# A change to a kernel

A Trainium2 kernel in raw Bass. Each change is traced through the code before it is run; then its result is given, and at the end why.

## The inputs

From the reference program:

~~~python
kernel_name = 'mk_conv_preact_d1_conv_nchw384_r2_6287c4'
_drawn_inputs = setup_inputs
def setup_inputs(seed: int=0):
    np.random.seed(seed)
    _w = jnp.asarray
    def _rec_inputs():
        import jax
        import jax.numpy as jnp
        _gk = jax.random.key(seed)
        x = -0.0001538 + 1 * jax.random.normal(jax.random.fold_in(_gk, 1), (16, 192, 32, 32), jnp.float32)
        return x
    x = _rec_inputs()
    def _L0_conv_setup():
        import jax, jax.numpy as jnp
        import numpy as np
        DIM = 192
        DIM_HEAD = 32
        NUM_HEAD = DIM // DIM_HEAD
        SCALE = DIM_HEAD ** (-0.5)
        key = jax.random.key(seed)
        k1, k2, k3, k4 = jax.random.split(key, 4)
        x = jax.random.normal(k1, (16, DIM, 32, 32), dtype=jnp.float32)
        qkv_w = jax.random.normal(k2, (3 * DIM, DIM), dtype=jnp.float32) * DIM ** (-0.5)
        proj_w = jax.random.normal(k3, (DIM, DIM), dtype=jnp.float32) * DIM ** (-0.5)
        proj_b = jax.random.normal(k4, (DIM,), dtype=jnp.float32) * 0.01
        return {'x': x, 'qkv_w': qkv_w, 'proj_w': proj_w, 'proj_b': proj_b}
    _L0_conv_all = _L0_conv_setup()
    _L0_conv_in = {k: v for k, v in _L0_conv_all.items() if k in ('qkv_w', 'proj_w', 'proj_b')}
    del _L0_conv_all
    return {'x': x, 'L0_conv_qkv_w': _L0_conv_in['qkv_w'], 'L0_conv_proj_w': _L0_conv_in['proj_w'], 'L0_conv_proj_b': _L0_conv_in['proj_b']}
def setup_inputs(seed=0):
    import zlib
    import numpy as np
    out = dict(_drawn_inputs(seed))
    spreads = {}
    factors = {'L0_conv_proj_b': 6.007}
    for name, (base, spread) in spreads.items():
        noise = np.random.default_rng([zlib.crc32(name.encode()), seed]).standard_normal(out[name].shape)
        drawn = base * np.exp(spread * noise) if base else spread * noise
        out[name] = jnp.asarray(drawn.astype(out[name].dtype))
    for name, factor in factors.items():
        out[name] = (out[name] * factor).astype(out[name].dtype)
    return out
~~~

## The kernel

This version passes the check below.

~~~python
from contextlib import ExitStack
from math import sqrt
import numpy as np
import concourse.bass as bass
from concourse import mybir
F32 = mybir.dt.float32
F16 = mybir.dt.float16
ALU = mybir.AluOpType
ACT = mybir.ActivationFunctionType
AX_X = mybir.AxisListType.X
BATCH = 16
C = 192
H = W = 32
N = H * W
HEADS = 6
D = C // HEADS
GROUPS = 32
GROUP = C // GROUPS
EPS = 1e-5
SCALE = D ** -0.5
P = 128
HALF = 512
HALVES = N // HALF
TILES = N // P
PAIRS = HEADS // 2
SLOTS = PAIRS * TILES
CB = C - P
SCORE_UNITS = 4
SCORE_BANKS = 2
MAX_BANKS = 3
MAX_UNITS = SCORE_UNITS * SLOTS // MAX_BANKS
RING = 4
PAIR_RING = 4
OM = C // 2
STACK = 3 * D
SHIFTED = STACK + 2
SHIFT = 2.0 ** 15
LIMIT = 8192.0
XHAT_MAX = sqrt(GROUP * N)
PROJ_LIMIT = 64.0
LEAD = 12
SHIFT_SLOTS = {5: 1, 13: 2, 21: 0}
STATS_AT = ((20, 1), (20, 3), (21, 1), (21, 3))
AGGREGATE_AT = (22, 2)
MEAN_SLOT, VAR_SLOT = 0, 2
XHAT_AT = ((4, 1), (4, 3), (6, 1), (6, 3), (7, 1), (7, 3), (8, 3), (9, 3))
XLO_SLOTS = (8, 10)
QK_FIRST_SLOTS = (12, 13, 14, 15, 16, 17)
QK_SECOND_SLOTS = (17, 19, 22)
V_SECOND_SLOTS = (14, 15, 18, 20)
V_SLOTS = (8, 10, 11, 22)
QK_SLOTS = (12, 16, 19)
QK_LATE_SLOTS = (3, 4, 6)
PROJ_SLOTS = (14, 15, 18, 20)
STACK_SLOTS = {7: 0, 9: 1, 11: 2}
LOAD_SLOT = 10
HEADS_TAKEN = TILES
SUMS_TAKEN = TILES + 5
SUMS_SPREAD = TILES + 6
INVERTED = TILES + 7
INV_SPREAD = TILES + 8
DIVIDED = TILES + 9
MOVED = (23, 20, 20)
QUAD = 4
QUAD_ADDED = QUAD + 2
QUAD_COUNTED = QUAD + 5
COUNT_UNIT, HEADS_UNIT, SUMS_UNIT = 3, 2, 3
STATS = 9
XHAT = 8
LO = 2
MOVE = 16
ATTN_MOVES = 4
STACK_MOVES = 6
class Step:
    def __init__(self, b, at, extras):
        self.b = b
        self.parity = at % 2
        self.attend = 0 <= at < BATCH
        self.follow = 0 <= at + 1 < BATCH
        self.project_in = 0 <= at + 2 < BATCH
        self.take_stats = 0 <= at + 3 < BATCH
        self.tail = 0 <= at - 1 < BATCH
        self.qk_slots = {-2: QK_FIRST_SLOTS, -1: QK_SECOND_SLOTS}.get(at, QK_SLOTS)
        self.v_slots = V_SECOND_SLOTS if at == -1 else V_SLOTS
        self.late = at >= 0 and self.follow
        self.extras = extras
    def extra(self, s):
        if s in SHIFT_SLOTS and (self.follow if SHIFT_SLOTS[s] == 0 else self.attend):
            return "shift", SHIFT_SLOTS[s]
        if self.project_in and s in (MEAN_SLOT, VAR_SLOT):
            return ("mean", 0) if s == MEAN_SLOT else ("var", 0)
        if self.follow and s in self.v_slots:
            return "v", self.v_slots.index(s)
        if self.project_in and s in self.qk_slots:
            return "qk", self.qk_slots.index(s)
        if self.late and s in QK_LATE_SLOTS:
            return "qk", len(QK_SLOTS) + QK_LATE_SLOTS.index(s)
        if self.tail and s in PROJ_SLOTS:
            return "proj", PROJ_SLOTS.index(s)
        return None
    def maxed(self, s):
        if s < SLOTS - LEAD:
            return (self.b, self.parity, s + LEAD) if self.attend else None
        return (self.b + 1, 1 - self.parity, s + LEAD - SLOTS) if self.follow else None
    def shifted(self, pair):
        return (self.b + 1, 1 - self.parity) if pair == 0 else (self.b, self.parity)
    def made(self, i):
        return (self.b + 2, self.parity) if i < len(self.qk_slots) else (self.b + 1, 1 - self.parity)
    def ordinal(self, slot):
        return self.extras + sum(self.extra(s) is not None for s in range(slot))
    def due(self, s, offset, every):
        at = s - offset
        if at % every == 0 and at >= 0 and self.attend:
            return [(self.b, self.parity, at // every)]
        if at % every == 0 and -SLOTS <= at < 0 and self.tail:
            return [(self.b - 1, 1 - self.parity, (at + SLOTS) // every)]
        return []
    def moved(self, s):
        return [x for p in range(PAIRS) for x in self.due(s, MOVED[p], TILES) if x[2] == p]
SPREAD = 4 * HALF // P
SETUP = 19
LOOP_FIRST, LOOP_END = 1, 13
def run_steps(eng, step):
    extras = 0
    for at in range(-3, LOOP_FIRST):
        st = Step(at, at, extras)
        step(st)
        extras = st.ordinal(SLOTS)
    per = Step(LOOP_FIRST, LOOP_FIRST, 0).ordinal(SLOTS)
    with eng.Fori(0, (LOOP_END - LOOP_FIRST) // 2) as i:
        for k in range(2):
            step(Step(2 * i + (LOOP_FIRST + k), LOOP_FIRST + k, 2 * per * i + (extras + per * k)))
    extras += per * (LOOP_END - LOOP_FIRST)
    for at in range(LOOP_END, BATCH + 1):
        st = Step(at, at, extras)
        step(st)
        extras = st.ordinal(SLOTS)
def due(count):
    return not isinstance(count, int) or count > 0
def group_norm_attention(nc, x, qkv_wT, proj_wT, proj_b, group_mean, identity, out):
    with ExitStack() as ctx:
        def sb(name, shape, dt):
            return ctx.enter_context(nc.sbuf_tensor(name, shape, dt))
        def psum(name, shape):
            return ctx.enter_context(nc.psum_tensor(name, shape, F32))
        def sem(name):
            return ctx.enter_context(nc.semaphore(name))
        scores_ps = psum("scores_ps", [P, SCORE_BANKS, HALF])
        max_ps = psum("max_ps", [P, MAX_BANKS, HALF])
        extra_ps = psum("extra_ps", [P, HALF])
        heads_ps = psum("heads_ps", [P, HALF])
        sums_ps = psum("sums_ps", [P, HALF])
        q_stack = sb("q_stack", [P, 2, HEADS, N], F16)
        k_stack = sb("k_stack", [P, 2, HEADS, N], F16)
        v_sb = sb("v_sb", [P, 2, TILES, C], F32)
        probs = sb("probs", [P, 2, RING, N], F32)
        prob_pairs = sb("prob_pairs", [P, 2, PAIR_RING, N], F32)
        xhat_a_hi = sb("xhat_a_hi", [P, 2, N], F16)
        xhat_a_lo = sb("xhat_a_lo", [P, 2, N], F16)
        xhat_b = sb("xhat_b", [P, 2, N], F16)
        xhat = sb("xhat", [P, 2, N], F32)
        x_sb = sb("x_sb", [P, 2, N], F32)
        qk_hi = sb("qk_hi", [P, 3, N], F16)
        qk_lo = sb("qk_lo", [P, 3, N], F16)
        heads_sb = sb("heads_sb", [P, 2, HALF], F32)
        sums_sb = sb("sums_sb", [P, HALF], F32)
        sums_spread = sb("sums_spread", [P, SPREAD], F32)
        inv_spread = sb("inv_spread", [P, SPREAD], F32)
        inv_rows = nc.dram_tensor("inv_rows", (4, HALF), F32, kind="Internal").ap()
        inv_sb = sb("inv_sb", [P, HALF], F32)
        heads_out = sb("heads_out", [P, HALF], F32)
        heads_hi = sb("heads_hi", [P, HALF], F16)
        heads_lo = sb("heads_lo", [P, HALF], F16)
        attn_a_hi = sb("attn_a_hi", [P, N], F16)
        attn_a_lo = sb("attn_a_lo", [P, N], F16)
        attn_b = sb("attn_b", [P, N], F16)
        x_res = sb("x_res", [OM, 2, N], F32)
        projected = sb("projected", [OM, 2, HALF], F32)
        w_f32 = prob_pairs[:, 0, 0:2, 0:3 * C]
        wp_f32 = prob_pairs[:, 0, 2:4, 0:C]
        w_abs = prob_pairs[:, 1, 0:2, 0:3 * C]
        wp_abs = prob_pairs[:, 1, 2:4, 0:C]
        w_hi = sb("w_hi", [P, 2, 3 * C], F16)
        w_lo = sb("w_lo", [P, 2, 3 * C], F16)
        wp_hi = sb("wp_hi", [P, 2, C], F16)
        wp_lo = sb("wp_lo", [P, 2, C], F16)
        bias = sb("bias", [OM, 2], F32)
        mean_a = sb("mean_a", [P, 2, P], F32)
        mean_b = sb("mean_b", [CB, 2, P], F32)
        ident = sb("ident", [P, P], F32)
        ones = sb("ones", [P, P], F32)
        l1_max = sb("l1_max", [P, 4], F32)
        unscale = sb("unscale", [P, 4], F32)
        rescale = sb("rescale", [P, 4], F32)
        proj_unscale = sb("proj_unscale", [P, 1], F32)
        exp_scale = sb("exp_scale", [P, 1], F32)
        half_stats = sb("half_stats", [P, 2, HALVES, 6], F32)
        chan_stats = sb("chan_stats", [P, 2, 2], F32)
        neg_mu = sb("neg_mu", [P, 2], F32)
        mu_off = sb("mu_off", [P, 2], F32)
        mu_off2 = sb("mu_off2", [P, 2], F32)
        chan_var = sb("chan_var", [P, 2], F32)
        var_eps = sb("var_eps", [P, 2], F32)
        minus_half = sb("minus_half", [P, 2], F32)
        rstd = sb("rstd", [P, 2], F32)
        neg_mu_rstd = sb("neg_mu_rstd", [P, 2], F32)
        half_max = sb("half_max", [P, 2, TILES, HALVES], F32)
        neg_max = sb("neg_max", [P, 2 * TILES], F32)
        shift_rows = sb("shift_rows", [2 * TILES, 2, P], F16)
        const_loaded = sem("const_loaded")
        setup = sem("setup")
        l1_ready = sem("l1_ready")
        shift_set = sem("shift_set")
        x_loaded = sem("x_loaded")
        stats_step = sem("stats_step")
        halves_seen = sem("halves_seen")
        rstd_step = sem("rstd_step")
        xhat_ready = sem("xhat_ready")
        xlo_ready = sem("xlo_ready")
        max_filled = [sem(f"max_filled{i}") for i in range(MAX_BANKS)]
        max_read = [sem(f"max_read{i}") for i in range(MAX_BANKS)]
        extra_filled = sem("extra_filled")
        extra_freed = sem("extra_freed")
        qk_hi_ready = sem("qk_hi_ready")
        stacked = [sem(f"stacked{p}") for p in range(PAIRS)]
        neg_max_ready = sem("neg_max_ready")
        shift_step = sem("shift_step")
        shift_moved = sem("shift_moved")
        scores_ready = sem("scores_ready")
        probs_ready = sem("probs_ready")
        pairs_added = sem("pairs_added")
        heads_done = sem("heads_done")
        sums_done = sem("sums_done")
        quads_added = sem("quads_added")
        heads_taken = sem("heads_taken")
        sums_taken = sem("sums_taken")
        sums_spread_out = sem("sums_spread_out")
        inverted = sem("inverted")
        inv_gathered = sem("inv_gathered")
        inv_broadcast = sem("inv_broadcast")
        divided = sem("divided")
        heads_hi_ready = sem("heads_hi_ready")
        heads_lo_ready = sem("heads_lo_ready")
        proj_taken = sem("proj_taken")
        residual_added = sem("residual_added")
        attn_moved = sem("attn_moved")
        res_loaded = sem("res_loaded")
        y_stored = sem("y_stored")
        block = ctx.enter_context(nc.Block())
        @block.sync
        def _(sp):
            sp.dma_start(w_f32[:, 0, :], qkv_wT[0:P, :]).then_inc(const_loaded, MOVE)
            for r in range(2):
                sp.dma_start(w_f32[CB * r:CB * (r + 1), 1, :], qkv_wT[P:C, :]).then_inc(const_loaded, MOVE)
            sp.dma_start(wp_f32[:, 0, :], proj_wT[0:P, :]).then_inc(const_loaded, MOVE)
            for r in range(2):
                sp.dma_start(wp_f32[CB * r:CB * (r + 1), 1, :], proj_wT[P:C, :]).then_inc(const_loaded, MOVE)
            sp.dma_start(bias[:, :], proj_b).then_inc(const_loaded, MOVE)
            sp.dma_start(ident[:, :], identity).then_inc(const_loaded, MOVE)
            sp.dma_start(mean_a[:, 0, :], group_mean[0:P, 0:P]).then_inc(const_loaded, MOVE)
            sp.dma_start(mean_b[:, 0, :], group_mean[P:C, 0:P]).then_inc(const_loaded, MOVE)
            for r in range(2):
                to = slice(CB * r, CB * (r + 1))
                sp.dma_start(mean_a[:, 1, to], group_mean[0:P, P:C]).then_inc(const_loaded, MOVE)
                sp.dma_start(mean_b[:, 1, to], group_mean[P:C, P:C]).then_inc(const_loaded, MOVE)
            def load_x(j):
                sp.dma_start(x_sb[:, 0, :], x[j, 0:P, :]).then_inc(x_loaded, MOVE)
                for r in range(2):
                    sp.dma_start(x_sb[CB * r:CB * (r + 1), 1, :], x[j, P:C, :]).then_inc(x_loaded, MOVE)
            load_x(0)
            sp.sem_inc(y_stored, MOVE)
            def stack_pair(par, p):
                for stack, row, parts in ((q_stack, 2 * D * p, (qk_hi, qk_lo, qk_hi)),
                                          (k_stack, C + 2 * D * p, (qk_hi, qk_hi, qk_lo))):
                    for n, part in enumerate(parts):
                        sp.dma_start(stack[D * n:D * (n + 1), par, 2 * p:2 * p + 2, :],
                                     part[row % P:row % P + 2 * D, row // P, :]).then_inc(stacked[p], MOVE)
            def step(st):
                b = st.b
                for s in range(SLOTS):
                    if s == QK_FIRST_SLOTS[-1] + 1 and not st.follow and st.project_in:
                        sp.wait_ge(extra_freed, st.ordinal(s))
                        for p in range(PAIRS):
                            stack_pair(st.parity, p)
                    if s in STACK_SLOTS and st.late:
                        sp.wait_ge(extra_freed, st.ordinal(QK_LATE_SLOTS[-1]) + 1)
                        stack_pair(1 - st.parity, STACK_SLOTS[s])
                    if s > 0 and st.extra(s - 1) is not None and st.extra(s - 1)[0] == "shift":
                        p = st.extra(s - 1)[1]
                        j, par = st.shifted(p)
                        sp.wait_ge(shift_step, 2 * (PAIRS * j + p + 1))
                        for part in range(2):
                            sp.dma_start(q_stack[STACK + part:STACK + part + 1, par, 2 * p:2 * p + 2, :],
                                         shift_rows[:, part, :]).then_inc(shift_moved, MOVE)
                    for j, par, p in st.due(s, SUMS_SPREAD, TILES):
                        k = PAIRS * j + p
                        sp.wait_ge(sums_taken, k + 1)
                        sp.dma_start(sums_spread[:, :], sums_sb[0:P:D, :]
                                     ).then_inc(sums_spread_out, MOVE)
                    for j, par, p in st.due(s, INV_SPREAD, TILES):
                        k = PAIRS * j + p
                        sp.wait_ge(inverted, k + 1)
                        sp.dma_start(inv_rows[:, :].rearrange("g (q n) -> (g q) n", n=SPREAD),
                                     inv_spread[:, :]).then_inc(inv_gathered, MOVE)
                        sp.wait_ge(inv_gathered, MOVE * (k + 1))
                        sp.dma_start(inv_sb[:, :], inv_rows[:, :].unsqueeze(1).broadcast_to([4, D, HALF])
                                     ).then_inc(inv_broadcast, MOVE)
                    for j, par, p in st.moved(s):
                        if p == 0 and st.tail:
                            sp.wait_ge(residual_added, 4 * b)
                        else:
                            sp.wait_ge(heads_lo_ready, PAIRS * j + p + 1)
                        for half in range(HALVES):
                            n, rows = slice(HALF * half, HALF * (half + 1)), slice(2 * D * half, 2 * D * (half + 1))
                            for lo, (to, row) in enumerate((((attn_a_hi, 0), (attn_a_lo, 0)),
                                                            ((attn_a_hi, 2 * D), (attn_a_lo, 2 * D)),
                                                            ((attn_b, 0), (attn_b, 2 * D)))[p]):
                                sp.dma_start(to[row:row + 2 * D, n],
                                             (heads_hi, heads_lo)[lo][rows, :]).then_inc(attn_moved, MOVE)
                    if s == 4 and st.tail:
                        sp.wait_ge(y_stored, MOVE * b)
                        sp.dma_start(x_res[:, :, :],
                                     x[b - 1, :, :].rearrange("(t p) n -> p t n", p=OM)).then_inc(res_loaded, MOVE)
                    if s == LOAD_SLOT and st.project_in and not (isinstance(b, int) and b + 3 >= BATCH):
                        sp.wait_ge(xhat_ready, XHAT * (b + 3))
                        load_x(b + 3)
                    if s == SLOTS - 1 and st.tail:
                        sp.wait_ge(residual_added, 4 * b)
                        sp.dma_start(out[b - 1, :, :].rearrange("(t p) n -> p t n", p=OM),
                                     x_res[:, :, :]).then_inc(y_stored, MOVE)
            run_steps(sp, step)
            sp.wait_ge(y_stored, MOVE * (BATCH + 1))
        @block.tensor
        def _(pe):
            pe.wait_ge(setup, 5)
            for i in range(4):
                ps = extra_ps[:, 0:C] if i == 3 else (scores_ps[:, i, 0:C] if i < 2 else max_ps[:, 0, 0:C])
                w = (wp_abs[:, :, :] if i == 3 else w_abs[:, :, C * i:C * (i + 1)])
                pe.matmul(ps, ones[:, :], w[:, 0, :], start=True, stop=False)
                last = pe.matmul(ps, ones[0:CB, :], w[0:CB, 1, :], start=False, stop=True)
            last.then_inc(l1_ready, 1)
            def row_max(st, s, u):
                j, par, s = st.maxed(s)
                p, tile = divmod(s, TILES)
                a, half = divmod(u, 2)
                h = 2 * p + a
                turn, bank = divmod(SCORE_UNITS * s + u, MAX_BANKS)
                g = MAX_UNITS * j + turn
                if tile == 0 and u == 0:
                    pe.wait_ge(stacked[p], MOVE * STACK_MOVES * (j + 1))
                if due(g):
                    pe.wait_ge(max_read[bank], g)
                pe.matmul(max_ps[:, bank, :], q_stack[0:STACK, par, h, P * tile:P * (tile + 1)],
                          k_stack[0:STACK, par, h, HALF * half:HALF * (half + 1)],
                          start=True, stop=True).then_inc(max_filled[bank], 1)
            def fill(st, s, part):
                kind, i = st.extra(s)
                g = st.ordinal(s)
                if part == 0 and due(g):
                    pe.wait_ge(extra_freed, g)
                last = None
                if kind == "shift" and part == 0:
                    pe.wait_ge(neg_max_ready, PAIRS * st.shifted(i)[0] + i + 1)
                    last = pe.transpose(extra_ps[0:2 * TILES, 0:P], neg_max[:, :], ident[:, :])
                elif kind in ("mean", "var") and part == 0:
                    pe.wait_ge(stats_step, STATS * (st.b + 2) + (6 if kind == "mean" else 9))
                    for t in range(2):
                        per_chan = (chan_stats[:, 0, 0:1], chan_stats[0:CB, 1, 0:1]) if kind == "mean" else \
                            (chan_var[:, 0:1], chan_var[0:CB, 1:2])
                        pe.matmul(extra_ps[:, t:t + 1], mean_a[:, t, :], per_chan[0], start=True, stop=False)
                        last = pe.matmul(extra_ps[:, t:t + 1], mean_b[:, t, :], per_chan[1],
                                         start=False, stop=True)
                elif kind == "qk":
                    t, half = divmod(i, 2)
                    j, par = st.made(i)
                    if i == 0 and part == 0:
                        pe.wait_ge(xlo_ready, LO * (j + 1))
                    o, n = slice(P * t, P * (t + 1)), slice(HALF * half, HALF * (half + 1))
                    last = product(part, extra_ps[:, :], w_hi[:, :, o], w_lo[:, :, o], xhat_a_hi[:, par, n],
                                   xhat_a_lo[:, par, n], xhat_b[:, par, n])
                elif kind == "v":
                    par, o = 1 - st.parity, slice(2 * C, 3 * C)
                    n = slice(P * (2 * i + part), P * (2 * i + part + 1))
                    to = extra_ps[:, C * part:C * (part + 1)]
                    pe.matmul(to, xhat_a_hi[:, par, n], w_hi[:, 0, o], start=True, stop=False)
                    pe.matmul(to, xhat_a_hi[:, par, n], w_lo[:, 0, o], start=False, stop=False)
                    pe.matmul(to, xhat_a_lo[:, par, n], w_hi[:, 0, o], start=False, stop=False)
                    pe.matmul(to, xhat_b[:, par, n], w_hi[:, 1, o], start=False, stop=False)
                    second = pe.matmul(to, xhat_b[0:CB, par, n], w_lo[0:CB, 1, o], start=False, stop=True)
                    last = second if part == 1 else None
                elif kind == "proj":
                    t, half = divmod(i, 2)
                    if i == 0 and part == 0:
                        pe.wait_ge(attn_moved, MOVE * ATTN_MOVES * PAIRS * st.b)
                    o, n = slice(OM * t, OM * (t + 1)), slice(HALF * half, HALF * (half + 1))
                    last = product(part, extra_ps[0:OM, :], wp_hi[:, :, o], wp_lo[:, :, o], attn_a_hi[:, n],
                                   attn_a_lo[:, n], attn_b[:, n])
                if last is not None:
                    last.then_inc(extra_filled, 1)
            def product(part, to, hi, lo, a_hi, a_lo, b):
                if part == 0:
                    pe.matmul(to, hi[:, 0, :], a_hi, start=True, stop=False)
                    pe.matmul(to, lo[:, 0, :], a_hi, start=False, stop=False)
                    pe.matmul(to, hi[:, 0, :], a_lo, start=False, stop=False)
                    return None
                pe.matmul(to, hi[:, 1, :], b, start=False, stop=False)
                return pe.matmul(to, lo[0:CB, 1, :], b[0:CB, :], start=False, stop=True)
            def score(st, s, u):
                p, tile = divmod(s, TILES)
                a, half = divmod(u, 2)
                h, g = 2 * p + a, SCORE_UNITS * (SLOTS * st.b + s) + u
                if tile == 0 and u == 0:
                    pe.wait_ge(shift_moved, MOVE * 2 * (PAIRS * st.b + p + 1))
                if due(g - SCORE_BANKS + 1):
                    pe.wait_ge(probs_ready, g - SCORE_BANKS + 1)
                pe.matmul(scores_ps[:, u_bank(s, u), :],
                          k_stack[0:SHIFTED, st.parity, h, P * tile:P * (tile + 1)],
                          q_stack[0:SHIFTED, st.parity, h, HALF * half:HALF * (half + 1)],
                          start=True, stop=True).then_inc(scores_ready, 1)
            def weigh(b, par, s):
                p, tile = divmod(s, TILES)
                pe.wait_ge(probs_ready, SCORE_UNITS * (SLOTS * b + s + 1))
                if tile == 0 and due(PAIRS * b + p):
                    pe.wait_ge(heads_taken, PAIRS * b + p)
                for half in range(HALVES):
                    for a in range(2):
                        at, h = D * (2 * half + a), 2 * p + a
                        last = pe.matmul(heads_ps[at:at + D, :],
                                         v_sb[:, par, tile, D * h:D * (h + 1)],
                                         probs[:, a, s % RING, HALF * half:HALF * (half + 1)],
                                         start=(tile == 0), stop=(tile == TILES - 1))
                last.then_inc(heads_done, 1)
            def count(b, q):
                p, first = divmod(q, 2)
                pe.wait_ge(quads_added, 4 * (SLOTS // QUAD * b + q + 1))
                if first == 0 and due(PAIRS * b + p):
                    pe.wait_ge(sums_taken, PAIRS * b + p)
                for half in range(HALVES):
                    for a in range(2):
                        at = D * (2 * half + a)
                        last = pe.matmul(sums_ps[at:at + D, :], ones[:, 0:D],
                                         prob_pairs[:, a, (2 * q + 1) % PAIR_RING, HALF * half:HALF * (half + 1)],
                                         start=(first == 0), stop=(first == 1))
                last.then_inc(sums_done, 1)
            pe.wait_ge(setup, SETUP)
            pe.wait_ge(shift_set, 1)
            def step(st):
                for s in range(SLOTS):
                    for u in range(SCORE_UNITS):
                        if st.attend:
                            score(st, s, u)
                        if u == 1:
                            if s == 0 and st.tail:
                                weigh(st.b - 1, 1 - st.parity, SLOTS - 1)
                            elif s > 0 and st.attend:
                                weigh(st.b, st.parity, s - 1)
                        if u >= 2 and st.extra(s) is not None:
                            fill(st, s, u - 2)
                        if u == COUNT_UNIT:
                            for j, par, q in st.due(s, QUAD_COUNTED, QUAD):
                                count(j, q)
                        if st.maxed(s) is not None:
                            row_max(st, s, u)
            run_steps(pe, step)
        @block.scalar
        def _(act):
            def take(st, s):
                kind, i = s > 0 and st.extra(s - 1) or (None, 0)
                if kind in ("qk", "v", "proj"):
                    g = st.ordinal(s - 1)
                    act.wait_ge(extra_filled, g + 1)
                if kind == "qk":
                    t, half = divmod(i, 2)
                    if i == 0 and due(st.b + 2):
                        for p in range(PAIRS):
                            act.wait_ge(stacked[p], MOVE * STACK_MOVES * (st.b + 2))
                    nc.scalar.copy(qk_hi[:, t, HALF * half:HALF * (half + 1)],
                                   extra_ps[:, :]).then_inc(qk_hi_ready, 1)
                elif kind == "v":
                    nc.scalar.copy(v_sb[:, 1 - st.parity, 2 * i:2 * i + 2, :].rearrange("p t c -> p (t c)"),
                                   extra_ps[:, 0:2 * C]).then_inc(extra_freed, 1)
                elif kind == "proj":
                    if i >= 2:
                        act.wait_ge(residual_added, 4 * (st.b - 1) + i - 1)
                    elif i == 0:
                        act.wait_ge(res_loaded, MOVE * st.b)
                    nc.scalar.activation(projected[:, i % 2, :], extra_ps[0:OM, :], ACT.Identity,
                                         bias=bias[:, i // 2:i // 2 + 1], scale=proj_unscale[0:OM, 0:1]
                                         ).then_inc(extra_freed, 1)
            def split_heads(st, s):
                for j, par, p in st.due(s, DIVIDED + 1, TILES):
                    k = PAIRS * j + p
                    act.wait_ge(divided, k + 1)
                    if due(k):
                        act.wait_ge(attn_moved, MOVE * ATTN_MOVES * k)
                    nc.scalar.copy(heads_hi[:, :], heads_out[:, :]).then_inc(heads_hi_ready, 1)
            def normalise(st, k):
                t, hi, half = k // 4, k // 2 % 2, k % 2
                if k == 0:
                    act.wait_ge(rstd_step, 2 * (st.b + 3))
                    if due(st.b + 2):
                        act.wait_ge(xlo_ready, LO * (st.b + 2))
                n = slice(HALF * half, HALF * (half + 1))
                to = (xhat[:, t, n], (xhat_a_hi, xhat_b)[t][:, st.parity, n])[hi]
                nc.scalar.activation(to, x_sb[:, t, n], ACT.Identity, bias=neg_mu_rstd[:, t:t + 1],
                                     scale=rstd[:, t:t + 1]).then_inc(xhat_ready, 1)
            def copy_heads(st, s):
                for j, par, p in st.due(s, HEADS_TAKEN, TILES):
                    k = PAIRS * j + p
                    act.wait_ge(heads_done, TILES * (k + 1))
                    if due(k - 1):
                        act.wait_ge(divided, k - 1)
                    nc.scalar.copy(heads_sb[:, (par + p) % 2, :], heads_ps[:, :]).then_inc(heads_taken, 1)
            def copy_sums(st, s):
                for j, par, p in st.due(s, SUMS_TAKEN, TILES):
                    k = PAIRS * j + p
                    act.wait_ge(sums_done, 2 * (k + 1))
                    if due(k):
                        act.wait_ge(sums_spread_out, MOVE * k)
                    nc.scalar.copy(sums_sb[:, :], sums_ps[:, :]).then_inc(sums_taken, 1)
            def between(st, s, u):
                if u == 1:
                    split_heads(st, s)
                if st.project_in and (s, u) in XHAT_AT:
                    normalise(st, XHAT_AT.index((s, u)))
                if u == HEADS_UNIT:
                    copy_heads(st, s)
                if u == SUMS_UNIT:
                    copy_sums(st, s)
            def step(st):
                for s in range(SLOTS):
                    take(st, s)
                    if st.attend:
                        for u in range(SCORE_UNITS):
                            a, half = divmod(u, 2)
                            g = SCORE_UNITS * (SLOTS * st.b + s) + u
                            if u == 0 and due(SLOTS * st.b + s - RING + 1):
                                act.wait_ge(heads_done, SLOTS * st.b + s - RING + 1)
                                act.wait_ge(pairs_added, 2 * (SLOTS // 2 * st.b + (s - RING) // 2 + 1))
                            act.wait_ge(scores_ready, g + 1)
                            nc.scalar.activation(probs[:, a, s % RING, HALF * half:HALF * (half + 1)],
                                                 scores_ps[:, u_bank(s, u), :], ACT.Exp,
                                                 scale=exp_scale[:, 0:1]).then_inc(probs_ready, 1)
                            between(st, s, u)
                    else:
                        for u in range(SCORE_UNITS):
                            between(st, s, u)
            run_steps(act, step)
        @block.gpsimd
        def _(pool):
            nc.gpsimd.memset(k_stack[STACK:SHIFTED, :, :, :], SHIFT).then_inc(shift_set, 1)
            def step(st):
                for s in range(SLOTS):
                    if st.project_in and s == VAR_SLOT:
                        pool.wait_ge(extra_freed, st.ordinal(s) + 1)
                        nc.gpsimd.tensor_tensor(rstd[:, :], var_eps[:, :], minus_half[:, :],
                                                ALU.pow).then_inc(rstd_step, 1)
                        pool.wait_ge(rstd_step, 2 * (st.b + 2) + 1)
                        nc.gpsimd.tensor_tensor(neg_mu_rstd[:, :], neg_mu[:, :], rstd[:, :],
                                                ALU.mult).then_inc(rstd_step, 1)
                    if st.project_in and s == XLO_SLOTS[0]:
                        pool.wait_ge(xhat_ready, XHAT * (st.b + 2) + XHAT // 2)
                        nc.gpsimd.tensor_tensor(xhat_a_lo[:, st.parity, :], xhat[:, 0, :],
                                                xhat_a_hi[:, st.parity, :], ALU.subtract).then_inc(xlo_ready, 1)
                    if st.project_in and s == XLO_SLOTS[1]:
                        pool.wait_ge(xhat_ready, XHAT * (st.b + 3))
                        if st.attend:
                            pool.wait_ge(pairs_added, 2 * (SLOTS // 2 * st.b + s // 2))
                        else:
                            pool.wait_ge(xlo_ready, 2 * (st.b + 2) + 1)
                        nc.gpsimd.tensor_tensor(xhat_b[CB:P, st.parity, :], xhat[CB:P, 1, :],
                                                xhat_b[CB:P, st.parity, :], ALU.subtract).then_inc(xlo_ready, 1)
                        pool.wait_ge(xlo_ready, 2 * (st.b + 3))
                    for j, par, p in st.due(s, DIVIDED, TILES):
                        k = PAIRS * j + p
                        pool.wait_ge(inv_broadcast, MOVE * (k + 1))
                        if due(k):
                            pool.wait_ge(heads_lo_ready, k)
                        nc.gpsimd.tensor_tensor(heads_out[:, :], heads_sb[:, (par + p) % 2, :], inv_sb[:, :],
                                                ALU.mult).then_inc(divided, 1)
                    for j, par, p in st.due(s, DIVIDED + 2, TILES):
                        k = PAIRS * j + p
                        pool.wait_ge(heads_hi_ready, k + 1)
                        nc.gpsimd.tensor_tensor(heads_lo[:, :], heads_out[:, :], heads_hi[:, :],
                                                ALU.subtract).then_inc(heads_lo_ready, 1)
                    if st.tail and s - 1 in PROJ_SLOTS:
                        i = PROJ_SLOTS.index(s - 1)
                        t, half = divmod(i, 2)
                        pool.wait_ge(extra_freed, st.ordinal(s - 1) + 1)
                        if i == 0:
                            pool.wait_ge(res_loaded, MOVE * st.b)
                        n = slice(HALF * half, HALF * (half + 1))
                        nc.gpsimd.tensor_tensor(x_res[:, t, n], projected[:, i % 2, :], x_res[:, t, n],
                                                ALU.add).then_inc(residual_added, 1)
                    if st.attend and s % 2 == 1:
                        j = s // 2
                        for a in range(2):
                            pool.wait_ge(probs_ready, SCORE_UNITS * (SLOTS * st.b + s) + 2 * (a + 1))
                            q = SLOTS // QUAD * st.b + (j - PAIR_RING) // 2
                            if a == 0 and j % 2 == 0 and due(q + 1):
                                pool.wait_ge(quads_added, 4 * (q + 1))
                            elif a == 0 and due(q + 1):
                                pool.wait_ge(sums_done, q + 1)
                            nc.gpsimd.tensor_tensor(prob_pairs[:, a, j % PAIR_RING, :],
                                                    probs[:, a, (s - 1) % RING, :],
                                                    probs[:, a, s % RING, :], ALU.add).then_inc(pairs_added, 1)
            run_steps(pool, step)
        @block.vector
        def _(dve):
            nc.vector.memset(minus_half[:, :], -0.5)
            nc.vector.memset(ones[:, :], 1.0).then_inc(setup, 1)
            dve.wait_ge(const_loaded, MOVE * 14)
            for t in range(2):
                for w, absolute in ((w_f32, w_abs), (wp_f32, wp_abs)):
                    nc.vector.scalar_tensor_tensor(out=absolute[:, t, :], in0=w[:, t, :], scalar=-1.0,
                                                   in1=w[:, t, :], op0=ALU.mult,
                                                   op1=ALU.max).then_inc(setup, 1)
            dve.wait_ge(l1_ready, 1)
            nc.vector.tensor_reduce(l1_max[:, 0:2], scores_ps[:, 0:2, 0:C], AX_X, ALU.max).then_inc(setup, 1)
            nc.vector.tensor_reduce(l1_max[:, 2:3], max_ps[:, 0, 0:C], AX_X, ALU.max).then_inc(setup, 1)
            nc.vector.tensor_reduce(l1_max[:, 3:4], extra_ps[:, 0:C], AX_X, ALU.max).then_inc(setup, 1)
            dve.wait_ge(setup, 8)
            nc.vector.tensor_scalar(unscale[:, 0:3], l1_max[:, 0:3], XHAT_MAX / LIMIT, 1e-30,
                                    ALU.mult, ALU.max).then_inc(setup, 1)
            nc.vector.tensor_scalar(unscale[:, 3:4], l1_max[:, 3:4], 1.0 / PROJ_LIMIT, 1e-30,
                                    ALU.mult, ALU.max).then_inc(setup, 1)
            dve.wait_ge(setup, 10)
            nc.vector.reciprocal(rescale[:, :], unscale[:, :]).then_inc(setup, 1)
            nc.vector.tensor_scalar(exp_scale[:, :], unscale[:, 0:1], unscale[:, 1:2], SCALE,
                                    ALU.mult, ALU.mult)
            nc.vector.tensor_scalar(proj_unscale[:, :], unscale[:, 2:3], unscale[:, 3:4], None, ALU.mult)
            dve.wait_ge(setup, 11)
            for i in range(3):
                sec = slice(C * i, C * (i + 1))
                nc.vector.tensor_scalar(w_f32[:, :, sec], w_f32[:, :, sec], rescale[:, i:i + 1], None,
                                        ALU.mult).then_inc(setup, 1)
            nc.vector.tensor_scalar(wp_f32[:, :, :], wp_f32[:, :, :], rescale[:, 3:4], None,
                                    ALU.mult).then_inc(setup, 1)
            dve.wait_ge(setup, 15)
            nc.vector.tensor_copy(w_hi[:, :, :], w_f32[:, :, :]).then_inc(setup, 1)
            nc.vector.tensor_copy(wp_hi[:, :, :], wp_f32[:, :, :]).then_inc(setup, 1)
            dve.wait_ge(setup, 17)
            nc.vector.tensor_tensor(w_lo[:, :, :], w_f32[:, :, :], w_hi[:, :, :], ALU.subtract).then_inc(setup, 1)
            nc.vector.tensor_tensor(wp_lo[:, :, :], wp_f32[:, :, :], wp_hi[:, :, :],
                                    ALU.subtract).then_inc(setup, 1)
            def half_statistics(st, n):
                t, half = divmod(n, 2)
                if n == 0:
                    dve.wait_ge(x_loaded, MOVE * 3 * (st.b + 4))
                nc.vector.bn_stats(half_stats[:, t, half, :],
                                   x_sb[:, t, HALF * half:HALF * (half + 1)]).then_inc(stats_step, 1)
            def statistics(st):
                dve.wait_ge(stats_step, STATS * (st.b + 3) + 4)
                dve.sem_inc(halves_seen, 1)
                for t in range(2):
                    nc.vector.bn_aggr(chan_stats[:, t, :],
                                      half_stats[:, t, :, :].rearrange("p a b -> p (a b)")).then_inc(stats_step, 1)
            def row_max(st, s, u):
                j, par, s = st.maxed(s)
                p, tile = divmod(s, TILES)
                a, half = divmod(u, 2)
                k = PAIRS * j + p
                turn, bank = divmod(SCORE_UNITS * s + u, MAX_BANKS)
                dve.wait_ge(max_filled[bank], MAX_UNITS * j + turn + 1)
                if tile == 0 and u == 0 and due(k):
                    dve.wait_ge(neg_max_ready, k)
                nc.vector.tensor_reduce(half_max[:, a, tile, half:half + 1], max_ps[:, bank, :], AX_X,
                                        ALU.max).then_inc(max_read[bank], 1)
            def read(st, s):
                kind, i = st.extra(s)
                g = st.ordinal(s)
                if kind == "shift":
                    k = PAIRS * st.shifted(i)[0] + i
                    dve.wait_ge(extra_filled, g + 1)
                    if due(k):
                        dve.wait_ge(shift_moved, MOVE * 2 * k)
                    turned = extra_ps[0:2 * TILES, 0:P]
                    nc.vector.tensor_scalar(shift_rows[:, 0, :], turned, 1.0 / SHIFT, None,
                                            ALU.mult).then_inc(shift_step, 1)
                    dve.wait_ge(shift_step, 2 * k + 1)
                    nc.vector.scalar_tensor_tensor(out=shift_rows[:, 1, :], in0=turned, scalar=1.0 / SHIFT,
                                                   in1=shift_rows[:, 0, :], op0=ALU.mult,
                                                   op1=ALU.subtract).then_inc(shift_step, 1)
                    dve.wait_ge(shift_step, 2 * k + 2)
                    dve.sem_inc(extra_freed, 1)
                elif kind == "mean":
                    j = st.b + 2
                    dve.wait_ge(extra_filled, g + 1)
                    nc.vector.tensor_tensor(mu_off[:, :], chan_stats[:, :, 0], extra_ps[:, 0:2],
                                            ALU.subtract).then_inc(stats_step, 1)
                    nc.vector.tensor_scalar(neg_mu[:, :], extra_ps[:, 0:2], -1.0, None,
                                            ALU.mult).then_inc(extra_freed, 1)
                    dve.wait_ge(stats_step, STATS * j + 7)
                    nc.vector.tensor_tensor(mu_off2[:, :], mu_off[:, :], mu_off[:, :],
                                            ALU.mult).then_inc(stats_step, 1)
                    dve.wait_ge(stats_step, STATS * j + 8)
                    nc.vector.tensor_tensor(chan_var[:, :], chan_stats[:, :, 1], mu_off2[:, :],
                                            ALU.add).then_inc(stats_step, 1)
                elif kind == "var":
                    dve.wait_ge(extra_filled, g + 1)
                    nc.vector.tensor_scalar(var_eps[:, :], extra_ps[:, 0:2], EPS, None,
                                            ALU.add).then_inc(extra_freed, 1)
                elif kind == "qk":
                    t, half = divmod(i, 2)
                    n = slice(HALF * half, HALF * (half + 1))
                    dve.wait_ge(qk_hi_ready, 6 * st.made(i)[0] + i + 1)
                    nc.vector.tensor_tensor(qk_lo[:, t, n], extra_ps[:, :], qk_hi[:, t, n],
                                            ALU.subtract).then_inc(extra_freed, 1)
            def add_quad(j, q, a, half):
                n = slice(HALF * half, HALF * (half + 1))
                dve.wait_ge(pairs_added, 4 * (SLOTS // QUAD * j + q) + 3 + a)
                second = prob_pairs[:, a, (2 * q + 1) % PAIR_RING, n]
                nc.vector.tensor_tensor(second, prob_pairs[:, a, 2 * q % PAIR_RING, n], second,
                                        ALU.add).then_inc(quads_added, 1)
            def step(st):
                for s in range(SLOTS):
                    for u in range(SCORE_UNITS):
                        for half in range(HALVES):
                            for j, par, q in st.due(s, QUAD_ADDED + half, QUAD):
                                if u % 2 == 1:
                                    add_quad(j, q, u // 2, half)
                        if u == 0 and s > 0 and st.extra(s - 1) is not None:
                            read(st, s - 1)
                        if st.take_stats and (s, u) in STATS_AT:
                            half_statistics(st, STATS_AT.index((s, u)))
                        if st.take_stats and (s, u) == AGGREGATE_AT:
                            statistics(st)
                        if st.maxed(s) is not None:
                            row_max(st, s, u)
                    for j, par, p in st.due(s, INVERTED, TILES):
                        k = PAIRS * j + p
                        dve.wait_ge(sums_spread_out, MOVE * (k + 1))
                        if due(k):
                            dve.wait_ge(inv_gathered, MOVE * k)
                        nc.vector.reciprocal(inv_spread[:, :], sums_spread[:, :]).then_inc(inverted, 1)
                    if st.maxed(s) is not None and st.maxed(s)[2] % TILES == TILES - 1:
                        j, par, at = st.maxed(s)
                        for bank in range(MAX_BANKS):
                            dve.wait_ge(max_read[bank], MAX_UNITS * j
                                        + (SCORE_UNITS * (at + 1) - bank + MAX_BANKS - 1) // MAX_BANKS)
                        nc.vector.tensor_reduce(neg_max[:, :],
                                                half_max[:, :, :, :].rearrange("p a t h -> p (a t) h"),
                                                AX_X, ALU.max, negate=True).then_inc(neg_max_ready, 1)
            run_steps(dve, step)
def u_bank(s, u):
    return (SCORE_UNITS * s + u) % SCORE_BANKS
def kernel(x, L0_conv_qkv_w, L0_conv_proj_w, L0_conv_proj_b):
    import concourse.bacc as bacc
    from concourse.bass_utils import run_bass_kernel_spmd
    channel = np.arange(C) // GROUP
    paired = np.arange(C).reshape(PAIRS, 2, D).transpose(0, 2, 1).reshape(C)
    order = np.concatenate([paired, C + paired, np.arange(2 * C, 3 * C)])
    arrays = {
        "x": np.ascontiguousarray(x).reshape(BATCH, C, N),
        "qkv_wT": np.ascontiguousarray(np.asarray(L0_conv_qkv_w).T[:, order]),
        "proj_wT": np.ascontiguousarray(np.asarray(L0_conv_proj_w).T),
        "proj_b": np.ascontiguousarray(np.asarray(L0_conv_proj_b).reshape(2, OM).T),
        "group_mean": np.where(channel[:, None] == channel[None, :], np.float32(1.0 / GROUP), np.float32(0.0)),
        "identity": np.eye(P, dtype=np.float32),
    }
    nc = bacc.Bacc("TRN2", target_bir_lowering=False, num_devices=1)
    ins = [nc.dram_tensor(name, a.shape, mybir.dt.from_np(a.dtype), kind="ExternalInput").ap()
           for name, a in arrays.items()]
    out = nc.dram_tensor("out", (BATCH, C, N), F32, kind="ExternalOutput").ap()
    group_norm_attention(nc, *ins, out)
    r = run_bass_kernel_spmd(nc, [arrays], core_ids=[0])
    return r.results[0]["out"].reshape(BATCH, C, H, W)
~~~

## The check

Each version is built for the chip and then run in the instruction-level simulator with its race detector on. The run must end, and the outputs must be finite and agree with the reference within bounds. A version can fail by a data race, a semaphore race, a deadlock, NaN or inf, wrong values, a read of memory that it has not written, or a refusal by the build. The simulator fills memory that was never written with NaN and refuses most reads of bytes that still belong to an earlier tile. The race detector takes semaphore waits and drains, with what follows from them, as order. Queue order serves between TensorE's matmuls and transposes, except in the row-tile case below; on another engine it does not order a compute instruction's write after an earlier compute instruction's read, whatever the distance. It also counts as data races, when nothing orders them, two engines on one PSUM bank and 32-partition quadrant, reads included; two matmuls from different row tiles of one tiling mode into one bank and quadrant; and two Pool instructions in which different Q7 cores both read or both write the same 16 partitions, the cores being counted from each operand's start partition. A wait on an engine's compute instruction covers its earlier compute instructions. Most reads of SBUF or PSUM bytes last written under another tensor's name are refused, padding included.

## Change 1, to the kernel above

~~~diff
--- before.py
+++ after.py
@@ -43,12 +43,12 @@
 STATS_AT = ((20, 1), (20, 3), (21, 1), (21, 3))
 AGGREGATE_AT = (22, 2)
 MEAN_SLOT, VAR_SLOT = 0, 2
-XHAT_AT = ((4, 1), (4, 3), (6, 1), (6, 3), (7, 1), (7, 3), (8, 3), (9, 3))
+XHAT_AT = ((3, 3), (4, 1), (4, 3), (6, 1), (7, 1), (7, 3), (8, 1), (9, 1))
 XLO_SLOTS = (8, 10)
 QK_FIRST_SLOTS = (12, 13, 14, 15, 16, 17)
 QK_SECOND_SLOTS = (17, 19, 22)
 V_SECOND_SLOTS = (14, 15, 18, 20)
-V_SLOTS = (8, 10, 11, 22)
+V_SLOTS = (8, 10, 11, 23)
 QK_SLOTS = (12, 16, 19)
 QK_LATE_SLOTS = (3, 4, 6)
 PROJ_SLOTS = (14, 15, 18, 20)
~~~

### Trace

1. The diff, hunk by hunk:
   - `XHAT_AT` becomes `((3, 3), (4, 1), (4, 3), (6, 1), (7, 1), (7, 3), (8, 1), (9, 1))`. It moves six of the eight ScalarE `normalise` calls; k = 4 and 5 stay at (7, 1) and (7, 3). Touched: `xhat`, `xhat_a_hi`, `xhat_b`, `x_sb`, `rstd`, `neg_mu_rstd`, and semaphores `xhat_ready`, `rstd_step`, `xlo_ready`.
   - `V_SLOTS` becomes `(8, 10, 11, 23)`. The fourth v product moves from slot 22 to slot 23. Touched: the `extra_ps` bank, `v_sb[:, par, 6:8, :]`, `extra_filled`, `extra_freed`, and every ordinal.

2. Can the first `normalise`, now at (3, 3), run before `rstd` exists? It executes `act.wait_ge(rstd_step, 2 * (st.b + 3))`. For at = -2 that is 2. Pool makes both increments at `VAR_SLOT` 2, after `extra_freed` reaches `ordinal(2) + 1` = 2. VectorE gives the second one in `read(st, 2)` at s = 3, u = 0, after TensorE filled slot 2 at u = 2, 3. Could ScalarE at (3, 3) block that chain? TensorE's slot 2 needs exps only up to slot 2, already issued, and Pool's wait precedes its slot 3 pair. No cycle arises.

3. Does the early write of `xhat` hit a reader? k = 0 also waits `xlo_ready >= LO * (st.b + 2)`, which covers both Pool subtractions of the previous step. k = 2, 3 write `xhat_a_hi[:, st.parity, n]` at (4, 3) and (6, 1). The last earlier readers of that parity are the previous step's v products. The `rstd_step` wait follows from this step's mean and var matmuls, which come later in TensorE's order, so those reads are covered.

4. Consumers of the new schedule: Pool at slot 8 needs `XHAT * (b + 2) + 4`, met by k = 3 at (6, 1). Pool at slot 10 needs all eight, the last at (9, 1). The positions ascend, so the order of k is unchanged. `load_x` at slot 10 waits `xhat_ready >= XHAT * (b + 3)`. The first hunk closes.

5. Who uses slot 23? `SLOTS = PAIRS * TILES` = 3 * 8 = 24, so slots run 0..23. `extra(23)`: 23 is not a key of `SHIFT_SLOTS`, so with `follow` true it returns `("v", 3)`. At at = -1 the list is `V_SECOND_SLOTS`, so the first step to use slot 23 is at = 0.

6. The producer: TensorE at s = 23, u = 2, 3 calls `fill`, and the final matmul does `last.then_inc(extra_filled, 1)`. The consumer: ScalarE's `take(st, s)` looks at `s > 0 and st.extra(s - 1) or (None, 0)`. For s = 23 it sees extra(22), which is now None. For s = 0 of the next step it yields `(None, 0)`. Does anything look at extra(23)? Only s = 24 would, and `for s in range(SLOTS)` never reaches it. The VectorE `read` has the same `s > 0 ... extra(s - 1)` form, and has no v branch anyway. So the copy into `v_sb[:, par, 6:8]` and its `extra_freed` increment are never emitted.

7. Is the fill still counted? `run_steps` passes `extras = st.ordinal(SLOTS)`, which sums slots 0..23 inclusive.
   - at = -3: 0.
   - at = -2: mean, var, six qk = 8.
   - at = -1: mean, var, three qk, four v, shift at 21 = 10, total 18.
   - at = 0: mean, var, three shifts, four v, three qk, three late qk = 15, total 33. Slot 23 has ordinal 32.
   
   Releases emitted through the end of at = 0 are therefore 32, one short of 33.

8. Next use, at = 1, slot 0: `extra(0)` is `("mean", 0)`, with g = 33. TensorE passes u = 0 and u = 1, then at u = 2 `fill` runs `pe.wait_ge(extra_freed, 33)` with the semaphore at 32 at most. Could another engine supply one? Every later `extra_freed` increment follows an `extra_filled` wait or a `qk_hi_ready` that follows one. VectorE's mean read waits `extra_filled >= 34`, which needs this blocked fill. Pool's var work waits for `extra_freed >= 35`. No release arrives.

9. Could the missing `v_sb` tiles be met sooner? Tile 6 of sample 1 is first read by `weigh(1, par, 6)`, issued in slot 7 of at = 1, behind the block in slot 0. NaN from those bytes is not reached. The final v matmul at slot 23 writes `extra_ps` after `extra_freed >= 32`, so its bank is free: no race there. Later steps with `follow` true, including those of every `Fori` trip, repeat the omission, but their slot 23 is not reached.

10. Weighing: the moved `normalise` calls stay ordered. The slot 23 v product has no consumer while its ordinal is counted, so TensorE should stop for ever at slot 0, u = 2 of at = 1, with the other engines and SP waiting behind it. This holds on every schedule and precedes any read of the unwritten `v_sb` tiles. Forecast: a deadlock.

Verdict before the run: it deadlocks (chance of passing: 2 in 100).

### Result

The version deadlocked.

~~~text
DeadlockException: Deadlock detected!
simulate(): machine quiescent with 7 timeline(s) still parked — deadlock:
  Core 0: PE waits for ACT, ACT waits for PE.
  The program has branches, so an instruction said to be still to come may never run.
  Core 0: PE is stuck at I-11461 (FusedRegOps, just before kernel.py:370): extra_freed (Sem117) is 32 and must be >= 33. ACT I-6105 (TensorCopy, kernel.py:480) would add 1, but comes 100 instructions after I-5851, where ACT is stuck; 76 more instructions would add to it.
  Core 0: ACT is stuck at I-5851 (Activation, kernel.py:541): scores_ready (Sem125) is 99 and must be >= 100. PE I-1487 (Matmult, kernel.py:416) adds 1 on each pass of its loop, and PE is stuck in that loop at I-11461; 479 more instructions would add to it.
  Core 0: DVE is stuck at I-9614 (TensorReduce, kernel.py:667): max_filled2 (Sem112) is 48 and must be >= 49. PE I-1530 (Matmult, kernel.py:353) would add 1, but comes 5 instructions after I-11461, where PE is stuck; 143 more instructions would add to it.
  Core 0: SP is stuck at I-165 (DMACopy, kernel.py:318): heads_lo_ready (Sem139) is 1 and must be >= 2. PL I-8326 (TensorTensor, kernel.py:584) would add 1, but comes 8 instructions after I-11615, where PL is stuck; 16 more instructions would add to it.
  Core 0: PL is stuck at I-11615 (FusedRegOps, just before kernel.py:604): probs_ready (Sem126) is 99 and must be >= 102. ACT I-5828 (Activation, kernel.py:541) adds 1 on each pass of its loop, and ACT is stuck in that loop at I-5851; 479 more instructions would add to it.
~~~

## Trying a fix

Step 6 found it, with the counts of steps 7 and 8: PE's line shows `extra_freed` 32 against 33. A repair must supply ScalarE's missing `take` for slot 23; calling it after the slot loop keeps the new `V_SLOTS`. No other consumer misses slot 23.

~~~diff
--- before.py
+++ after.py
@@ -546,4 +546,5 @@
                         for u in range(SCORE_UNITS):
                             between(st, s, u)
+                take(st, SLOTS)
             run_steps(act, step)
         @block.gpsimd
~~~

`take(st, SLOTS)` reads `extra(23)`, waits for ordinal 32 plus one, copies tiles 6 and 7 into the parity of the next sample and releases the bank, before slot 0 of the next step. TensorE's slot 23 fill needs only earlier exps and the slot 21 release, so no new cycle appears. The copy precedes the exps that `weigh` awaits. Where `extra(23)` is None nothing is emitted. The remaining risk is a fault hidden behind the deadlock; a pass is likely. Chance of passing: 92 in 100.

The patched version passed the check.

The pass confirms that the missing `take` was the whole deadlock; the patched version was not run on a chip. The patch cures the fault and keeps both changed lines; the copy now stands behind slot 23's exps, and the next mean fill waits for it. Three corrections to the forecast: supplying the `take` is not the only repair, since moving the product back to slot 22 would give it a consumer as well; ordinal "32" belongs to at = 0; and the fill does not need "only" those two, since `row_max` calls queued earlier wait for `max_read`.

## Why change 1 failed

The rule comes from the code: where consumers look at `extra(s - 1)`, an extra belongs in a slot whose successor lies in the same step, or the last slot must be consumed beyond the loop, after it or at the start of the next step. Before the change the last v slot was 22, consumed at s = 23, and that protected these lines.

A chip would hang too, because the wait can never be met.

The trace in hindsight. The forecast was right. Step 6 decided it, by finding that no consumer looks at `extra(23)`; steps 7 and 8 turned that into the counts of the message. Step 1 is wrong to list every ordinal as touched: the moved v product was the last extra of its step and still is, so no fill changes its ordinal. Step 2 is inexact in saying that slot 2 is filled at u = 2, 3, since the var branch of `fill` issues its matmuls only for `part == 0`, at u = 2. The result confirms step 8's claim that no other engine supplies the missing release. The unwritten `v_sb` tiles of step 9 were not reached by the failing run; the patched version writes them after the slot loop. It also ran the moved `normalise` calls through all steps, and its pass bears out the ordering claimed in steps 2 to 4.

To carry over. When a slot table of a software pipeline changes and consumers look at `extra(s - 1)`, check whether an entry is the last slot of a step, and compare the fills counted by `ordinal` with the releases actually emitted across the step boundary.
